# A change to a kernel

A Trainium2 kernel in raw Bass. Each change is traced through the code before it is run; then its result is given, and at the end why.

## The kernel

This version passes the check below. Parts that the changes do not touch are left out, as marked.

~~~python
from contextlib import ExitStack
import concourse.bass as bass
from concourse import mybir
F32 = mybir.dt.float32
BF16 = mybir.dt.bfloat16
I16 = mybir.dt.int16
I32 = mybir.dt.int32
ALU = mybir.AluOpType
ACT = mybir.ActivationFunctionType
AX_X = mybir.AxisListType.X
P = 128
N = 12500
E = 212500
H = 256
NH, HD = 8, 32
NRBF = 64
EPS = 1e-5
BUCKETS = -(-N // P)
NPAD = BUCKETS * P
LAST_ROWS = N - (BUCKETS - 1) * P
SHIFT = 7
COLS = E // P
TAIL = E - COLS * P
GC = 8
GROUPS = -(-(COLS + 1) // GC)
CPAD = GROUPS * GC
BODY = 16
BODIES = GROUPS // BODY
LASTG = GROUPS - 1
LASTC = COLS - LASTG * GC
RING = 4
NOBUCKET = 200
CHUNKS = ((0, 1), (1, 3), (3, 7), (7, 11), (11, 13))
TMAX = 512
RB = 16
QB = 4
IDS = BUCKETS + 2
VBUCKETS = 62
PAIR_SHIFT = 12
PAIR = 1 << PAIR_SHIFT
NB = 9
BATCHES = -(-BUCKETS // NB)
LASTB = BUCKETS - (BATCHES - 1) * NB
TILE_SLOTS = (3, 4, 6, 7, 9, 10, 12, 13, 14)
UNIT = 2 * P
USHIFT = 8
DEPTH = 8
UNITS = -(-((E + BUCKETS * (UNIT - 1)) // UNIT) // DEPTH) * DEPTH
SLOTS = UNITS * UNIT
FULL = E // UNIT
REC = H + 4
R_CUT, R_DST, R_LOC = H, H + 1, H + 2
TAB = 3 * H
ZROWS = 16
ZPIECES = UNIT // ZROWS
KVDEPTH = 4
MDEPTH = 4
LAG = 3
QLAG = 1
BANKS = 4
NG = 7
NGROUPS = BUCKETS // NG
QC = 7
QCHUNKS = BUCKETS // QC
QAHEAD = 4
def build(nc, x, src, dst, rbf, weight, w1, b1, w2, b2, ln_w, ln_b, wq, bq, wk, bk, wv, bv, wo, bo, gate, out):
    recs = nc.dram_tensor("records", [SLOTS, REC], F32).ap()
    table = nc.dram_tensor("kvx_table", [NPAD, TAB], F32).ap()
    queries = nc.dram_tensor("query_table", [NPAD, H], F32).ap()
    base = nc.dram_tensor("x_plus_h", [NPAD, H], F32).ap()
    with ExitStack() as ctx:
        def sb(name, shape, dt, stack=ctx):
            return stack.enter_context(nc.sbuf_tensor(name, shape, dt))
        def sem(name):
            return ctx.enter_context(nc.semaphore(name))
# ... lines 76 to 79 left out
        prep(nc, sem, x, src, dst, rbf, weight, w1, b1, w2, b2, ln_w, ln_b, wq, bq, wk, bk, wv, bv, wo, bo,
             gate, recs, table, queries, base, ident, iota1, wos, unit_bucket)
        aggr = sb("aggr", [P, BUCKETS + QLAG, H], F32)
        edges(nc, sem, recs, table, queries, ident, iota1, unit_bucket, aggr)
        finish(nc, sem, base, out, ident, wos, aggr)
def prep(nc, sem, x, src, dst, rbf, weight, w1, b1, w2, b2, ln_w, ln_b, wq, bq, wk, bk, wv, bv, wo, bo,
         gate, recs, table, queries, base, ident, iota1, wos, unit_bucket):
    with ExitStack() as st:
        def sb(name, shape, dt=F32):
            return st.enter_context(nc.sbuf_tensor(name, shape, dt))
        def ps(name, shape, dt=F32):
            return st.enter_context(nc.psum_tensor(name, shape, dt))
# ... lines 92 to 108 left out
        both = sb("both", [P, VBUCKETS // 2])
# ... lines 110 to 163 left out
        equal = eq[:].rearrange("p a t -> p (a t)")
        rT_ps = ps("rT_ps", [P, 4 * P])
        hid_ps = [ps(f"hid_ps{h}", [P, 4 * P]) for h in range(2)]
        w_ps = [ps(f"w_ps{k}", [P, 2, H]) for k in range(2)]
        tq_ps = ps("tq_ps", [P, 4 * P])
        kv_ps = ps("kv_ps", [P, 4 * P])
        cs_ps = ps("cs_ps", [P, TMAX])
        rank_ps = [hid_ps[0][:], hid_ps[1][:], w_ps[0][:].rearrange("p a f -> p (a f)"), w_ps[1][:].rearrange("p a f -> p (a f)")]
        s = {n: sem("a_" + n) for n in (
# ... lines 173 to 184 left out
        NPAR = 16 * 17
        SEGMENTS = ((0, 1), (1, 2), (2, 3), (3, 7), (7, 9), (9, 10), (10, 11), (11, 12), (12, 13))
        def bodies(eng, body):
            for lo, hi in SEGMENTS:
                if hi - lo == 1:
                    body(lo, lo)
                else:
                    with eng.Fori(lo, hi) as i:
                        body(i, lo)
        def tiles_of(batch):
            return LASTB if batch == BATCHES - 1 else NB
        block = st.enter_context(nc.Block())
        @block.sync
        def _(sp):
            sp.wait_ge(s["filled"], 3)
            for to, of, loaded in ((src_i, src, "src_loaded"), (dst_i, dst, "edges_loaded"), (wgt, weight, "edges_loaded")):
                sp.dma_start(to[:, 0:COLS], of[0:COLS * P].rearrange("(p t) -> p t", p=P)).then_inc(s[loaded], 16)
                sp.dma_start(to[0:TAIL, COLS:COLS + 1], of[COLS * P:E].rearrange("(p t) -> p t", t=1)).then_inc(s[loaded], 16)
            for to, of in ((w1d[0:NRBF, :], w1), (w1d[NRBF:P, :], w1),
                           (w2s[:], w2.rearrange("(c p) n -> p c n", p=P)), (wos[:], wo.rearrange("(c p) n -> p c n", p=P)),
                           (wqs[:], wq.rearrange("(c p) n -> p c n", p=P)),
                           (wkvs[:, :, 0:H], wk.rearrange("(c p) n -> p c n", p=P)),
                           (wkvs[:, :, H:2 * H], wv.rearrange("(c p) n -> p c n", p=P)),
                           (lnw_b[:], ln_w.partition_broadcast(P)), (lnb_b[:], ln_b.partition_broadcast(P)),
                           (b2b[:], b2.partition_broadcast(P)), (gate_b[:], gate.partition_broadcast(P)),
                           (b1t[:, 0:1], b1[0:P].rearrange("(p a) -> p a", a=1)), (b1t[:, 1:2], b1[P:H].rearrange("(p a) -> p a", a=1)),
                           (bq_b[:], bq.partition_broadcast(P)), (bkv_b[:, 0:H], bk.partition_broadcast(P)),
                           (bkv_b[:, H:2 * H], bv.partition_broadcast(P)), (bo_b[:], bo.partition_broadcast(P))):
                sp.dma_start(to, of).then_inc(s["params_loaded"], 16)
            sp.wait_ge(s["consts"], 2)
            sp.dma_start(recs[FULL * UNIT:, :].rearrange("(u n s) f -> u n (s f)", n=ZPIECES, s=ZROWS),
                         zero[0:UNITS - FULL, :].unsqueeze(1).to_broadcast([UNITS - FULL, ZPIECES, ZROWS * REC])).then_inc(s["zeros_stored"], 16)
            def load(g, q, turned):
                if turned is not None:
                    sp.wait_ge(s["rbf_turned"], turned)
                of = rbf_v[:, g * GC:(g + 1) * GC, :] if isinstance(g, int) else rbf_v[:, bass.ds(g * GC, GC), :]
                sp.dma_start(rbf_in[:, q].rearrange("p (c f) -> p c f", c=GC), of).then_inc(rbf_loaded[q], 16)
            sp.wait_ge(s["filled"], 4)
            for q in range(RING):
                load(q, q, None)
            with sp.Fori(1, GROUPS // RING - 1) as i:
                for q in range(RING):
                    load(i * RING + q, q, i * RING + q - RING + 1)
            for q in range(RING - 1):
                load(LASTG - RING + 1 + q, q, LASTG - 2 * RING + 2 + q)
            sp.wait_ge(s["rbf_turned"], LASTG - RING + 1)
            last_in = rbf_in[:, RING - 1].rearrange("p (c f) -> p c f", c=GC)
            sp.dma_start(last_in[:, 0:LASTC, :], rbf_v[:, LASTG * GC:COLS, :]).then_inc(rbf_loaded[RING - 1], 16)
            sp.dma_start(last_in[0:TAIL, LASTC, :], rbf[COLS * P:E, :]).then_inc(rbf_loaded[RING - 1], 16)
        @block.gpsimd
        def _(pool):
            pool.memset(src_i[:, COLS:CPAD], NOBUCKET << SHIFT).then_inc(s["filled"], 1)
            pool.memset(dst_i[:, COLS:CPAD], 0).then_inc(s["filled"], 1)
            pool.memset(wgt[:, COLS:CPAD], 0.0).then_inc(s["filled"], 1)
            pool.memset(rbf_in[:, RING - 1, :], 0.0).then_inc(s["filled"], 1)
            pool.iota(ids[:, :], [[1, IDS]], base=0, channel_multiplier=0, allow_small_or_imprecise_dtypes=True).then_inc(s["consts"], 1)
            pool.memset(zero, 0.0).then_inc(s["consts"], 1)
            pool.memset(ident[:, :], 0.0).then_inc(s["consts"], 1)
            pool.memset(ones_f[:, :], 1.0).then_inc(s["consts"], 1)
            pool.memset(zero98[:, :], 0.0).then_inc(s["consts"], 1)
            pool.memset(mhalf[:, :], -0.5).then_inc(s["consts"], 1)
            pool.iota(iota1[:, :], [[1, P]], base=1, channel_multiplier=0, allow_small_or_imprecise_dtypes=True).then_inc(s["consts"], 1)
            pool.iota(piece[:, :], [[1, ZPIECES]], base=0, channel_multiplier=0, allow_small_or_imprecise_dtypes=True).then_inc(s["consts"], 1)
            pool.iota(unit_no, [[1, UNITS]], base=0, channel_multiplier=0, allow_small_or_imprecise_dtypes=True).then_inc(s["consts"], 1)
            pool.wait_ge(s["consts"], 9)
            pool.affine_select(out=ident[:, :], in_=ident[:, :], compare_op=ALU.not_equal, fill=1.0, base=0,
                               pattern=[[-1, P]], channel_multiplier=1).then_inc(s["consts"], 1)
            pool.affine_select(out=tri_f[:, :], in_=ones_f[:, :], compare_op=ALU.is_gt, fill=0.0, base=0,
                               pattern=[[1, P]], channel_multiplier=-1).then_inc(s["consts"], 1)
            pool.memset(single[:, 0:P - 1], 0.0)
            pool.memset(single[:, P:], 0.0)
            pool.memset(single[:, P - 1:P], 1.0).then_inc(s["single_ready"], 1)
            pool.memset(meta[:, :, 3], 0.0).then_inc(s["meta_ready"], 1)
            pool.wait_ge(s["edges_loaded"], 16 * 4)
            pool.tensor_copy(meta[:, :, 0], wgt).then_inc(s["meta_ready"], 1)
            pool.wait_ge(s["zeros_stored"], 16)
            pool.wait_ge(s["ends_ready"], 1)
            for c in range(ZPIECES):
                pool.indirect_dma_start(pieces, bass.IndirectOffsetOnAxis(ap=last_piece[:, c:c + 1], axis=0),
                                        zero[0:BUCKETS, :], None, bounds_check=UNITS * ZPIECES - 1, oob_is_err=False).then_inc(s["tails_zeroed"], 16)
            pool.wait_ge(s["tails_zeroed"], 16 * ZPIECES)
            def power(i, lo, h):
                n = tiles_of(lo)
                pool.wait_ge(s["ve_done"], i * 2 + h + 1)
                pool.tensor_tensor(r0[:, h, 0:n], ve[:, h, 0:n], mhalf[:, 0:n], ALU.pow).then_inc(s["pow_done"], 1)
            def scatter(g, k):
                q = k % RING
                pool.wait_ge(s["w_out"], g * 4 + 4)
                pool.wait_ge(s["placed"], g + 1)
                pool.sem_inc(s["placed_waited"], 1)
                tail = isinstance(g, int) and g == LASTG
                for t in range(LASTC if tail else GC):
                    pool.indirect_dma_start(recs, bass.IndirectOffsetOnAxis(ap=slot_i[:, q, t:t + 1], axis=0),
                                            rows[:, q, t, :], None).then_inc(scattered[q], 16)
                if tail:
                    pool.indirect_dma_start(recs, bass.IndirectOffsetOnAxis(ap=slot_i[0:TAIL, q, LASTC:LASTC + 1], axis=0),
                                            rows[0:TAIL, q, LASTC, :], None).then_inc(s["tail_stored"], 16)
            def body(i, lo):
                for k in range(BODY):
                    if lo < BATCHES and k in (2, 10):
                        power(i, lo, (2, 10).index(k))
                    scatter(i * BODY + k, k)
            bodies(pool, body)
            pool.wait_ge(s["tail_stored"], 16)
            for q in range(RING):
                pool.wait_ge(scattered[q], 16 * (GC * (GROUPS // RING) - (GC - LASTC) * (q == RING - 1)))
        @block.vector
        def _(dve):
            steps = [0]
            def link(ins):
                steps[0] += 1
                ins.then_inc(s["v"], 1)
                dve.wait_ge(s["v"], steps[0])
# ... lines 298 to 311 left out
            def tally(m, q):
                dve.scalar_tensor_tensor(equal[:, q * CPAD:(q + 1) * CPAD], pair, ids[:, bass.ds(m, 1)], worth, ALU.is_equal, ALU.mult,
                                         accum_out=both[:, bass.ds(m, 1)]).then_inc(s["tallied"], 1)
            tally(0, 0)
            tally(1, 1)
# ... lines 317 to 352 left out
            def compare(b, m, chunk, nth):
                lo, hi = CHUNKS[chunk]
                if m == 0 and not (isinstance(nth, int) and nth == 0):
                    dve.wait_ge(s["settled"], nth)
                c0, T = lo * BODY * GC, (hi - lo) * BODY * GC
                dve.tensor_scalar(eq[:, m, 0:T], bucket[:, c0:c0 + T], ids[:, bass.ds(b, 1)], None, ALU.is_equal).then_inc(s["compared"], 1)
            def count_up(b, m, chunk, nth):
                lo, hi = CHUNKS[chunk]
                T = (hi - lo) * BODY * GC
                dve.wait_ge(s["compared"], nth + 1)
                if not (isinstance(nth, int) and nth == 0):
                    dve.wait_ge(s["settled"], nth)
                dve.tensor_tensor_scan(cs_ps[:, 0:T], eq[:, m, 0:T], eq[:, m, 0:T], run[:, bass.ds(b, 1)], ALU.add, ALU.max).then_inc(s["scanned"], 1)
            def settle(b, m, chunk, nth):
                lo, hi = CHUNKS[chunk]
                c0, T = lo * BODY * GC, (hi - lo) * BODY * GC
                dve.wait_ge(s["scanned"], nth + 1)
                dve.sem_inc(s["scan_waited"], 1)
                dve.copy_predicated(pos[:, c0:c0 + T], eq[:, m, 0:T].bitcast(I16), cs_ps[:, 0:T])
                dve.tensor_copy(run[:, bass.ds(b, 1)], cs_ps[:, T - 1:T]).then_inc(s["settled"], 1)
            def row_equal(n):
                if n > 1:
                    dve.wait_ge(s["row_counted"], n - 1)
                    dve.wait_ge(s["row_prod"], (n - 1) * (RB // QB))
                dve.tensor_tensor(eqT[:, n % 2], bucketT[:, n * RB:(n + 1) * RB].unsqueeze(2).to_broadcast([P, RB, BUCKETS]),
                                  ids[:, 0:BUCKETS].unsqueeze(1).to_broadcast([P, RB, BUCKETS]), ALU.is_equal).then_inc(s["row_eq"], 1)
            def row_pick(n):
                if n > 1:
                    dve.wait_ge(s["row_summed"], n - 1)
                for c in range(RB // QB):
                    dve.wait_ge(s["row_ranked"], n * (RB // QB) + c + 1)
                    of = rank_ps[c][:, 0:QB * BUCKETS].rearrange("p (r b) -> p r b", r=QB)
                    dve.tensor_tensor(prod[:, n % 2, c * QB:(c + 1) * QB], eqT[:, n % 2, c * QB:(c + 1) * QB], of, ALU.mult).then_inc(s["row_prod"], 1)
            def row_sum(n):
                dve.wait_ge(s["row_prod"], (n + 1) * (RB // QB))
                dve.tensor_reduce(posT[:, n * RB:(n + 1) * RB], prod[:, n % 2], AX_X, ALU.add).then_inc(s["row_summed"], 1)
            BLOCKS = P // RB
# ... lines 390 to 407 left out
            HU = UNITS // 2
# ... lines 409 to 471 left out
            def tables(i, lo, t):
                c = (i - 1) * NB + t
                dve.wait_ge(s["kv_done"], c + 1)
                if t == 0 and lo > 1:
                    dve.wait_ge(s["q_stored"], i * 16 - 16)
                dve.tensor_tensor(kvx[:, t, 0:2 * H], kv_ps[:, 0:2 * H], bkv_b[:], ALU.add).then_inc(s["kv_out"], 1)
                dve.wait_ge(s["q_done"], c + 1)
                dve.tensor_tensor(qf[:, t, :], tq_ps[:, H:2 * H], bq_b[:], ALU.add).then_inc(s["q_out"], 1)
# ... lines 480 to 512 left out
        def _(pe):
            pe.wait_ge(s["tallied"], VBUCKETS // 2 + 1)
            pe.wait_ge(s["consts"], 11)
            pe.matmul(kv_ps[:, 0:BUCKETS], ones_f[:], count[:], start=True, stop=True)
            pe.matmul(tq_ps[:, 0:BUCKETS], tri_f[:], count[:], start=True, stop=True).then_inc(s["totals"], 1)
            pe.wait_ge(s["chunk_out"], 2)
            pe.transpose(cs_ps[:, P:2 * P], chunk_f, ident[:]).then_inc(s["chunk_turned"], 1)
# ... lines 520 to 523 left out
            HU = UNITS // 2
            pe.wait_ge(s["unit_ready"], 2)
            for k, to in enumerate((kv_ps, tq_ps)):
                m = pe.matmul(to[0:1, 0:HU], ones_f[0:BUCKETS, 0:1], unit_no[:, k * HU:(k + 1) * HU], start=True, stop=True)
            m.then_inc(s["units_found"], 1)
            pe.wait_ge(s["single_ready"], 1)
            for n in range(P // RB):
                pe.wait_ge(s["row_eq"], n + 1)
                for c in range(RB // QB):
                    if n:
                        pe.wait_ge(s["row_prod"], (n - 1) * (RB // QB) + c + 1)
                    pe.matmul(rank_ps[c][:, 0:QB * BUCKETS], tri_inc[:], eqT[:, n % 2, c * QB:(c + 1) * QB].rearrange("p r b -> p (r b)"),
                              start=True, stop=False, skip_group_check=True)
                    for r in range(QB):
                        p = n * RB + c * QB + r
                        m = pe.matmul(rank_ps[c][:, r * BUCKETS:(r + 1) * BUCKETS], ident[:, p:p + 1].to_broadcast([P, P]), run[:, 0:BUCKETS],
                                      start=False, stop=(r == QB - 1), skip_group_check=True)
                    m.then_inc(s["row_ranked"], 1)
                for r in range(RB):
                    p = n * RB + r
                    m = pe.matmul(cs_ps[:, 2 * P:2 * P + BUCKETS], single[:, P - 1 - p:2 * P - 1 - p], eqT[:, n % 2, r], start=(p == 0), stop=(p == P - 1), skip_group_check=True)
                m.then_inc(s["row_counted"], 1)
            pe.wait_ge(s["row_summed"], P // RB)
            pe.transpose(w_ps[1][:, 0, 0:P], posT, ident[:]).then_inc(s["row_turned"], 1)
            pe.wait_ge(s["params_loaded"], NPAR)
            def turn(g, k, i, final):
                pe.wait_ge(rbf_loaded[k % RING], 16 * (GROUPS // RING + 1) if final else (i * (BODY // RING) + k // RING) * 16 + 16)
                if not (isinstance(g, int) and g == 0):
                    pe.wait_ge(s["rT_out"], g)
                for c in range(4):
                    m = pe.transpose(rT_ps[:, c * P:(c + 1) * P], rbf_in[:, k % RING, c * P:(c + 1) * P], ident[:])
                m.then_inc(s["rbf_turned"], 1)
            def hidden(g, k, c):
                if c == 0:
                    pe.wait_ge(s["rT_out"], g + 1)
                if not (isinstance(g, int) and g == 0 and c == 0):
                    pe.wait_ge(s["hid_out"], g * 2 + c)
                for h in range(2):
                    half = slice(h * NRBF, (h + 1) * NRBF)
                    m = pe.matmul(hid_ps[h][:], w1d[half, c * P:(c + 1) * P], rT[half, k % 2, :], start=True, stop=True)
                m.then_inc(s["hid_done"], 1)
            def filters(g, k, j):
                if j == 0:
                    pe.wait_ge(s["hid_out"], g * 2 + 2)
                if not (isinstance(g, int) and g == 0 and j < 2):
                    pe.wait_ge(s["w_out"], g * 4 + j - 1)
                for h in range(2):
                    for c in range(2):
                        m = pe.matmul(w_ps[j % 2][:, h, :], hid[:, k % 2, c, h, j * P:(j + 1) * P], w2s[:, c, :],
                                      start=(h == 0 and c == 0), stop=(c == 1), skip_group_check=True)
                m.then_inc(s["w_done"], 1)
            def node_turn(i, lo, t):
# ... lines 576 to 624 left out
        def _(act):
            def load_x(batch, lo):
                n = tiles_of(lo)
                if lo < BATCHES - 1:
                    rows_x = x[batch * NB * P:(batch + 1) * NB * P, :] if isinstance(batch, int) else x[bass.ds(batch * (NB * P), NB * P), :]
                    act.dma_start(xg[:, 0:n, :], rows_x.rearrange("(t p) f -> p t f", p=P)).then_inc(s["x_loaded"], 16)
                    return
                first = (BATCHES - 1) * NB * P
                whole = (BUCKETS - 1) * P
                act.dma_start(xg[:, 0:n - 1, :], x[first:whole, :].rearrange("(t p) f -> p t f", p=P)).then_inc(s["x_loaded"], 16)
                act.dma_start(xg[0:LAST_ROWS, n - 1, :], x[whole:N, :]).then_inc(s["x_loaded"], 16)
            load_x(0, 0)
            act.wait_ge(s["bucket_ready"], 3)
            def tally(b, q, n):
                if n is not None:
                    act.wait_ge(s["counted"], n)
                act.activation(tallied[:, q * CPAD:(q + 1) * CPAD], bucket[:], ACT.Sign, bias=cut[:, bass.ds(b, 1)],
                               accum_out=above[:, bass.ds(b, 1)]).then_inc(s["counted"], 1)
            for n in range(3):
                tally(VBUCKETS + n, n % 2, n - 1 if n >= 2 else None)
# ... lines 645 to 648 left out
            act.wait_ge(s["params_loaded"], NPAR)
            act.activation(wkvs[:, :, H:2 * H], wkvs[:, :, H:2 * H], ACT.Copy, scale=gate_b[:, 0:1]).then_inc(s["gated"], 1)
            act.activation(bkv_b[:, H:2 * H], bkv_b[:, H:2 * H], ACT.Copy, scale=gate_b[:, 0:1]).then_inc(s["gated"], 1)
            act.wait_ge(s["meta_ready"], 4)
            def evacuate(g, k):
                act.wait_ge(s["rbf_turned"], g + 1)
                if not (isinstance(g, int) and g < 2):
                    act.wait_ge(s["hid_done"], g * 2 - 2)
                act.activation(rT[:, k % 2, :], rT_ps[:], ACT.Copy).then_inc(s["rT_out"], 1)
            def silu(g, k, c):
                act.wait_ge(s["hid_done"], g * 2 + c + 1)
                if c == 0 and not (isinstance(g, int) and g < 2):
                    act.wait_ge(s["w_done"], g * 4 - 4)
                for h in range(2):
                    m = act.activation(hid[:, k % 2, c, h, :], hid_ps[h][:], ACT.Silu, bias=b1t[:, c:c + 1])
                m.then_inc(s["hid_out"], 1)
            def place(g, k, i, lo):
                q = k % RING
                if not (lo == 0 and k < RING):
                    act.wait_ge(scattered[q], (i * (BODY // RING) + k // RING) * (16 * GC))
                act.activation(rows[:, q, :, H:REC], meta[:, bass.ds(g * GC, GC), :], ACT.Copy)
                act.activation(slot_i[:, q, :], pos[:, bass.ds(g * GC, GC)], ACT.Copy, bias=-1.0).then_inc(s["placed"], 1)
            def prepare(i, lo, k):
                n = tiles_of(lo)
                if k == 6:
                    act.wait_ge(s["small"], i * 10 + 5)
                    if lo >= 1:
                        act.wait_ge(s["xn_done"], i)
                if k in (6, 7):
                    for t in range(0, 5) if k == 6 else range(5, n):
                        act.activation(hg[:, t, :], xg[:, t, :], ACT.Relu, bias=nb[:, 0, t:t + 1], scale=rs[:, 0, t:t + 1]).then_inc(s["h_done"], 1)
                if k == 12:
                    act.wait_ge(s["base_done"], i + 1)
                    to = base[bass.ds(i * (NB * P), n * P), :].rearrange("(t p) f -> p t f", p=P)
                    act.dma_start(to, xg[:, 0:n, :]).then_inc(s["base_stored"], 16)
                if k == 13 and lo < BATCHES - 1:
                    act.wait_ge(s["base_stored"], i * 16 + 16)
                    load_x(i + 1, lo + 1)
                if k == 14:
                    act.wait_ge(s["small"], i * 10 + 10)
                if k in (14, 15):
                    for t in range(0, 5) if k == 14 else range(5, n):
                        act.activation(hg[:, t, :], hg[:, t, :], ACT.Identity, bias=nb[:, 1, t:t + 1], scale=rs[:, 1, t:t + 1]).then_inc(s["z_done"], 1)
            def store(i, lo):
                n = tiles_of(lo - 1)
                c = i * NB if lo < BATCHES else BUCKETS
                to = bass.ds((i - 1) * (NB * P), n * P)
                act.wait_ge(s["kv_out"], c)
                act.dma_start(table[to, :].rearrange("(t p) f -> p t f", p=P), kvx[:, 0:n, :]).then_inc(s["table_stored"], 16)
                act.wait_ge(s["q_out"], c)
                act.dma_start(queries[to, :].rearrange("(t p) f -> p t f", p=P), qf[:, 0:n, :]).then_inc(s["q_stored"], 16)
            evacuate(0, 0)
            silu(0, 0, 0)
            silu(0, 0, 1)
            evacuate(1, 1)
            settled = (0, BUCKETS, 2 * BUCKETS, 2 * BUCKETS + 100, 2 * BUCKETS + 200)
            def body(i, lo):
                end = lo == BODIES - 1
                for c, (begun, _) in enumerate(CHUNKS):
                    if lo == begun and c == 0:
                        act.wait_ge(s["first_placed"], 1)
                    elif lo == begun:
                        act.wait_ge(s["settled"], settled[c])
                for k in range(BODY):
                    g = i * BODY + k
                    t = TILE_SLOTS.index(k) if 1 <= lo <= BATCHES and k in TILE_SLOTS[:tiles_of(lo - 1)] else None
                    more, more2 = not (end and k + 1 >= BODY), not (end and k + 2 >= BODY)
                    if more:
                        silu(g + 1, k + 1, 0)
                    place(g, k, i, lo)
                    if more:
                        silu(g + 1, k + 1, 1)
                    if more2:
                        evacuate(g + 2, k + 2)
                    if t is not None:
                        act.wait_ge(s["xnt_ps"], (i - 1) * NB + t + 1)
                        act.activation(xnT[:].rearrange("p k e -> p (k e)"), tq_ps[:, 0:H], ACT.Copy).then_inc(s["xnt_sb"], 1)
                    if lo < BATCHES:
                        prepare(i, lo, k)
                    if k == BODY - 1 and 1 <= lo <= BATCHES:
                        store(i, lo)
            bodies(act, body)
            act.wait_ge(s["base_stored"], 16 * BATCHES)
            act.wait_ge(s["table_stored"], 16 * BATCHES)
            act.wait_ge(s["q_stored"], 16 * BATCHES)
def edges(nc, sem, recs, table, queries, ident, iota1, unit_bucket, aggr):
    with ExitStack() as st:
        def sb(name, shape, dt=F32):
            return st.enter_context(nc.sbuf_tensor(name, shape, dt))
        def ps(name, shape, dt=F32):
            return st.enter_context(nc.psum_tensor(name, shape, dt))
        rec = sb("urec", [P, DEPTH, 2, REC])
        dst_i = sb("udst", [P, DEPTH, 2], I32)
        zeros_bf = sb("uzeros_bf", [P, H], BF16)
        kvx = sb("ukvx", [P, DEPTH, 2, TAB])
        iota_bf = sb("uiota_bf", [P, P], BF16)
        ohb = sb("uonehot_bf", [P, DEPTH, 2, P], BF16)
        ident_bf = sb("uident_bf", [P, P], BF16)
        oh = sb("uonehot", [P, DEPTH, 2, P])
        ohc = sb("uonehot_cut", [P, DEPTH, 2, P])
        ohT = sb("uonehotT", [P, 2, 2, P])
        sc = sb("uscores", [P, 2, 2, NH])
        mx = sb("umax", [P, 2, 2])
        ex = sb("uexp", [P, 2, 2, NH])
        sm = sb("usum", [P, 2, 2])
        rc = sb("urecip", [P, 2, 2])
        turn_ps = [ps(f"turn_ps{k}", [P, 4, P], BF16) for k in range(2)]
        q_ps = [ps(f"uq_ps{k}", [P, 2, H]) for k in range(2)]
        ag_ps = ps("ag_ps", [P, BANKS, 512])
        s = {n: sem("u_" + n) for n in (
            "zeroed", "narrow", "blank", "dst_ready", "dst_waited", "onehot_ready", "cut_ready", "turned", "ohT_ready", "qe_done",
            "qk_done", "phys_done", "scored", "weighted", "max_done", "exp_ready", "recip_done", "share_ready",
            "av_done", "ag_waited", "ag_done", "kept", "q_waited")}
        rec_in = [sem(f"u_rec_in{k}") for k in range(DEPTH)]
        q_in = sem("u_q_in")
        kvx_in = [sem(f"u_kvx_in{k}") for k in range(DEPTH)]
        TURNS = UNITS // DEPTH
        GATHER_AHEAD, SELECT_AHEAD, TURN_AHEAD = 5, 4, 2
        rec_v = recs.rearrange("(u p j) f -> u p j f", p=P, j=2)
        q_v = queries.rearrange("(b p) f -> p b f", p=P)
        ASKING = QCHUNKS - QAHEAD
        def bank(number):
            return ag_ps[:, bass.ds(nc.s_assert_within(number & (BANKS - 1), 0, BANKS - 1, skip_runtime_bounds_check_because="the mask leaves no more"), 1), 0:H].rearrange("p a f -> p (a f)")
        def turns(eng, body, asking=None):
            for k in range(DEPTH):
                body(k, k, 0, True, False)
            begin = 1
            if asking is not None:
                with eng.Fori(1, ASKING) as i:
                    for k in range(DEPTH):
                        asking(i, k)
                        body(i * DEPTH + k, k, i, False, False)
                begin = ASKING
                asking(ASKING, None)
            with eng.Fori(begin, TURNS - 1) as i:
                for k in range(DEPTH):
                    body(i * DEPTH + k, k, i, False, False)
            for k in range(DEPTH):
                body((TURNS - 1) * DEPTH + k, k, TURNS - 1, False, True)
        def ahead(fn, n, u, k, i, first, last):
            if not (last and k + n >= DEPTH):
                fn(u + n, (k + n) % DEPTH, i + (k + n) // DEPTH, first and k + n < DEPTH)
        def behind(fn, n, u, k, i, first):
            if not (first and k < n):
                fn(u - n, (k - n) % DEPTH, i - (k < n), first)
        block = st.enter_context(nc.Block())
        @block.sync
        def _(sp):
            sp.dma_start(aggr[:, QLAG:QLAG + QC, :], q_v[:, 0:QC, :]).then_inc(q_in, 16)
            def ask(i, k):
                if k == 0:
                    sp.wait_ge(q_in, i * 16 + 32)
                    sp.dma_start(aggr[:, bass.ds(i * QC + (QLAG + QAHEAD * QC), QC), :], q_v[:, bass.ds(i * QC + QAHEAD * QC, QC), :]).then_inc(q_in, 16)
            def unit(u, k, i, first, last):
                if not first:
                    sp.wait_ge(s["phys_done"], u - (DEPTH - 1))
                    sp.wait_ge(s["weighted"], u - (DEPTH - 1))
                    sp.wait_ge(s["cut_ready"], u - (DEPTH - 1))
                sp.dma_start(rec[:, k], rec_v[u] if isinstance(u, int) else rec_v[bass.ds(u, 1)].rearrange("a p j f -> p (a j) f")).then_inc(rec_in[k], 16)
                if first and k == DEPTH - 1:
                    sp.wait_ge(q_in, 16)
                    sp.dma_start(aggr[:, QLAG + QC:QLAG + QAHEAD * QC, :], q_v[:, QC:QAHEAD * QC, :]).then_inc(q_in, 16)
                    sp.wait_ge(q_in, 32)
                    sp.dma_start(aggr[:, QLAG + QAHEAD * QC:QLAG + (QAHEAD + 1) * QC, :], q_v[:, QAHEAD * QC:(QAHEAD + 1) * QC, :]).then_inc(q_in, 16)
            turns(sp, unit, ask)
        @block.gpsimd
        def _(pool):
            def gather(u, k, i, first):
                if first:
                    pool.wait_ge(s["blank"], u + 1)
                else:
                    pool.wait_ge(s["ag_done"], u - (DEPTH - 1))
                pool.wait_ge(s["dst_ready"], u + 1)
                pool.sem_inc(s["dst_waited"], 1)
                for j in range(2):
                    pool.indirect_dma_start(kvx[:, k, j, :], None, table,
                                            bass.IndirectOffsetOnAxis(ap=dst_i[:, k, j:j + 1], axis=0),
                                            bounds_check=NPAD - 1, oob_is_err=False).then_inc(kvx_in[k], 16)
            for k in range(GATHER_AHEAD):
                gather(k, k, 0, True)
            def unit(u, k, i, first, last):
                ahead(gather, GATHER_AHEAD, u, k, i, first, last)
            turns(pool, unit)
        @block.scalar
        def _(act):
            def destinations(u, k, i, first):
                act.wait_ge(rec_in[k], i * 16 + 16)
                act.activation(dst_i[:, k, :], rec[:, k, :, R_DST], ACT.Copy, bias=-1.0).then_inc(s["dst_ready"], 1)
            def evacuate(u, k, i, first):
                act.wait_ge(s["turned"], u + 1)
                if not (first and k < 2):
                    act.wait_ge(s["qe_done"], u - 1)
                act.activation(ohT[:, k % 2], turn_ps[k % 2][:, 0:2, :], ACT.Copy).then_inc(s["ohT_ready"], 1)
            def cut_off(u, k, i, first):
                act.wait_ge(s["onehot_ready"], u + 1)
                if not first:
                    act.wait_ge(s["ag_done"], u - (DEPTH - 1))
                for j in range(2):
                    m = act.activation(ohc[:, k, j, :], ohb[:, k, j, :], ACT.Copy, scale=rec[:, k, j, R_CUT:R_CUT + 1])
                m.then_inc(s["cut_ready"], 1)
            def share(u, k, i, first):
                act.wait_ge(s["recip_done"], u + 1)
                for j in range(2):
                    m = act.activation(oh[:, k, j, :], ohb[:, k, j, :], ACT.Copy, scale=rc[:, k % 2, j:j + 1])
                m.then_inc(s["share_ready"], 1)
            def exponent(u, k, i, first):
                q = k % 2
                act.wait_ge(s["max_done"], u + 1)
                if not (first and k < 2):
                    act.wait_ge(s["av_done"], u - 1)
                for j in range(2):
                    m = act.activation(ex[:, q, j, :], sc[:, q, j, :], ACT.Exp, bias=mx[:, q, j:j + 1], accum_out=sm[:, q, j:j + 1])
                m.then_inc(s["exp_ready"], 1)
            def keep(u, b):
                if isinstance(u, int) and u == 0:
                    act.wait_ge(s["zeroed"], 2)
                else:
                    act.wait_ge(s["ag_done"], u)
                    act.wait_ge(s["kept"], u)
                act.activation(aggr[:, bass.ds(b, 1), :].rearrange("p a f -> p (a f)"), bank(b + (BANKS - 1)), ACT.Copy).then_inc(s["kept"], 1)
            for k in range(GATHER_AHEAD):
                destinations(k, k, 0, True)
            bucket_of = [None] * DEPTH
            for k in range(TURN_AHEAD):
                evacuate(k, k, 0, True)
                cut_off(k, k, 0, True)
            def unit(u, k, i, first, last):
                if k == 0:
                    _, bucket_of[:] = nc.values_load_multi_w_load_instructions(
                        unit_bucket[0:1, 1:DEPTH + 1] if first else unit_bucket[0:1, bass.ds(u + 1, DEPTH)],
                        engines=[mybir.EngineType.Activation], min_val=0, max_val=BUCKETS - 1,
                        skip_runtime_bounds_check_because="the table was clamped to the last bucket where it was written")
                ahead(evacuate, TURN_AHEAD, u, k, i, first, last)
                ahead(cut_off, TURN_AHEAD, u, k, i, first, last)
                ahead(destinations, GATHER_AHEAD, u, k, i, first, last)
                behind(share, 2, u, k, i, first)
                exponent(u, k, i, first)
                if not (first and k < LAG):
                    keep(u - LAG, bucket_of[k])
            turns(act, unit)
            share(UNITS - 2, DEPTH - 2, TURNS - 1, False)
            share(UNITS - 1, DEPTH - 1, TURNS - 1, False)
            _, rest = nc.values_load_multi_w_load_instructions(unit_bucket[0:1, UNITS + 1:UNITS + 1 + DEPTH], engines=[mybir.EngineType.Activation], min_val=0, max_val=BUCKETS - 1,
                        skip_runtime_bounds_check_because="the table was clamped to the last bucket where it was written")
            for n in range(LAG):
                keep(UNITS - LAG + n, rest[n])
            act.wait_ge(s["ag_done"], UNITS)
            act.activation(aggr[:, QLAG + BUCKETS - 1, :], ag_ps[:, (BUCKETS - 1) % BANKS, 0:H], ACT.Copy).then_inc(s["kept"], 1)
        @block.tensor
        def _(pe):
            def turn(u, k, i, first):
                pe.wait_ge(s["onehot_ready"], u + 1)
                if not (first and k < 2):
                    pe.wait_ge(s["ohT_ready"], u - 1)
                for j in range(2):
                    m = pe.transpose(turn_ps[k % 2][:, j, :], ohb[:, k, j, :], ident_bf[:])
                m.then_inc(s["turned"], 1)
            def query(u, k, b, first):
                pe.wait_ge(s["ohT_ready"], u + 1)
                if not (first and k < 2):
                    pe.wait_ge(s["qk_done"], u - 1)
                for j in range(2):
                    m = pe.matmul(q_ps[k % 2][:, j, :], ohT[:, k % 2, j, :], aggr[:, bass.ds(b + QLAG, 1), :].rearrange("p a f -> p (a f)"), start=(j == 0), stop=True, skip_group_check=True)
                m.then_inc(s["qe_done"], 1)
            def aggregate(u, k, former, b, begin):
                if isinstance(u, int) and u == 0:
                    pe.wait_ge(s["zeroed"], 2)
                elif not (isinstance(u, int) and u < 3):
                    pe.wait_ge(s["kept"], u - 2)
                pe.wait_ge(s["cut_ready"], u + 1)
                pe.wait_ge(s["phys_done"], u + 1)
                pe.sem_inc(s["ag_waited"], 1)
                pe.matmul(ag_ps[:, 0, 0:H] if former is None else bank(former + 1), zeros_bf[:, 0:P], zeros_bf[:], start=True, stop=True, skip_group_check=True)
                to = bank(b)
                for j in range(2):
                    pe.matmul(to, ohc[:, k, j, :], kvx[:, k, j, 2 * H:3 * H], start=False, stop=False, skip_group_check=True)
                pe.wait_ge(s["av_done"], u + 1)
                pe.wait_ge(s["share_ready"], u + 1)
                for j in range(2):
                    m = pe.matmul(to, oh[:, k, j, :], kvx[:, k, j, H:2 * H], start=False, stop=(j == 1), skip_group_check=True)
                m.then_inc(s["ag_done"], 1)
            for k in range(TURN_AHEAD):
                turn(k, k, 0, True)
            pe.wait_ge(q_in, 16)
            query(0, 0, 0, True)
            near = [None] * (DEPTH + LAG + 2)
            def unit(u, k, i, first, last):
                ahead(turn, TURN_AHEAD, u, k, i, first, last)
                if k == 0:
                    _, near[:] = nc.values_load_multi_w_load_instructions(
                        unit_bucket[0:1, 0:DEPTH + LAG + 2] if first else unit_bucket[0:1, bass.ds(u, DEPTH + LAG + 2)],
                        engines=[mybir.EngineType.PE], min_val=0, max_val=BUCKETS - 1,
                        skip_runtime_bounds_check_because="the table was clamped to the last bucket where it was written")
                if first and k == QC - 1:
                    pe.wait_ge(q_in, 32)
                if not (last and k + 1 >= DEPTH):
                    query(u + 1, (k + 1) % DEPTH, near[k + LAG + 2], first and k + 1 < DEPTH)
                if not (first and k < LAG):
                    aggregate(u - LAG, (k - LAG) % DEPTH, None if first and k == LAG else near[k], near[k + 1], first)
            def asked(i, k):
                if k == DEPTH - 2:
                    pe.wait_ge(q_in, i * 16 + 32)
                    pe.sem_inc(s["q_waited"], 1)
                elif k is None:
                    pe.wait_ge(q_in, ASKING * 16 + 32)
                    pe.sem_inc(s["q_waited"], 1)
            turns(pe, unit, asked)
            _, rest = nc.values_load_multi_w_load_instructions(unit_bucket[0:1, UNITS:UNITS + DEPTH], engines=[mybir.EngineType.PE], min_val=0, max_val=BUCKETS - 1,
                        skip_runtime_bounds_check_because="the table was clamped to the last bucket where it was written")
            for n in range(LAG):
                aggregate(UNITS - LAG + n, DEPTH - LAG + n, rest[n], rest[n + 1], False)
        @block.vector
        def _(dve):
            def select(u, k, i, first):
                dve.wait_ge(rec_in[k], i * 16 + 16)
                if not first:
                    dve.wait_ge(s["cut_ready"], u - (DEPTH - 1))
                    dve.wait_ge(s["share_ready"], u - (DEPTH - 1))
                    dve.wait_ge(s["turned"], u - (DEPTH - 1))
                for j in range(2):
                    m = dve.tensor_scalar(ohb[:, k, j, :], iota_bf[:], rec[:, k, j, R_LOC:R_LOC + 1], None, ALU.is_equal)
                m.then_inc(s["onehot_ready"], 1)
            def query_key(u, k, i, first):
                q = k % 2
                dve.wait_ge(s["qe_done"], u + 1)
                dve.wait_ge(kvx_in[k], i * 32 + 32)
                dve.tensor_tensor(kvx[:, k, :, 0:H], q_ps[q][:], kvx[:, k, :, 0:H], ALU.mult).then_inc(s["qk_done"], 1)
            def physical(u, k, i, first):
                dve.tensor_tensor(kvx[:, k, :, 2 * H:3 * H], rec[:, k, :, 0:H], kvx[:, k, :, 2 * H:3 * H], ALU.mult).then_inc(s["phys_done"], 1)
            def score(u, k, i, first):
                q = k % 2
                dve.wait_ge(s["qk_done"], u + 1)
                if not (first and k < 2):
                    dve.wait_ge(s["exp_ready"], u - 1)
                dve.tensor_reduce(sc[:, q], kvx[:, k, :, 0:H].rearrange("p j (h d) -> p j h d", h=NH), AX_X, ALU.add).then_inc(s["scored"], 1)
            def weigh(u, k, i, first):
                q = k % 2
                dve.wait_ge(s["scored"], u + 1)
                dve.scalar_tensor_tensor(sc[:, q], sc[:, q], float(HD) ** -0.5, rec[:, k, :, R_CUT:R_CUT + 1].to_broadcast([P, 2, NH]), ALU.mult, ALU.mult).then_inc(s["weighted"], 1)
            def maximum(u, k, i, first):
                q = k % 2
                dve.wait_ge(s["weighted"], u + 1)
                dve.tensor_reduce(mx[:, q], sc[:, q], AX_X, ALU.max, negate=True).then_inc(s["max_done"], 1)
            def invert(u, k, i, first):
                q = k % 2
                dve.wait_ge(s["exp_ready"], u + 1)
                if not (first and k < 2):
                    dve.wait_ge(s["share_ready"], u - 1)
                dve.reciprocal(rc[:, q], sm[:, q]).then_inc(s["recip_done"], 1)
            def attend(u, k, i, first):
                q = k % 2
                dve.wait_ge(s["exp_ready"], u + 1)
                dve.tensor_tensor(kvx[:, k, :, H:2 * H].rearrange("p j (h d) -> p j h d", h=NH),
                                  kvx[:, k, :, H:2 * H].rearrange("p j (h d) -> p j h d", h=NH),
                                  ex[:, q].unsqueeze(3).to_broadcast([P, 2, NH, HD]), ALU.mult).then_inc(s["av_done"], 1)
            dve.tensor_copy(ident_bf[:], ident[:]).then_inc(s["narrow"], 1)
            dve.tensor_copy(iota_bf[:], iota1[:]).then_inc(s["narrow"], 1)
            for k in range(GATHER_AHEAD):
                dve.memset(kvx[:, k], 0.0).then_inc(s["blank"], 1)
            dve.wait_ge(s["narrow"], 2)
            for k in range(SELECT_AHEAD):
                select(k, k, 0, True)
            dve.memset(zeros_bf[:], 0.0).then_inc(s["zeroed"], 1)
            dve.memset(ag_ps[:], 0.0).then_inc(s["zeroed"], 1)
            for k in range(GATHER_AHEAD, DEPTH):
                dve.memset(kvx[:, k], 0.0).then_inc(s["blank"], 1)
            def unit(u, k, i, first, last):
                query_key(u, k, i, first)
                physical(u, k, i, first)
                ahead(select, SELECT_AHEAD, u, k, i, first, last)
                score(u, k, i, first)
                behind(invert, 1, u, k, i, first)
                weigh(u, k, i, first)
                maximum(u, k, i, first)
                behind(attend, 1, u, k, i, first)
            turns(dve, unit)
            U = UNITS
# ... lines 1026 to 1028 left out
def finish(nc, sem, base, out, ident, wos, aggr):
    with ExitStack() as st:
        def sb(name, shape, dt=F32):
            return st.enter_context(nc.sbuf_tensor(name, shape, dt))
        def ps(name, shape, dt=F32):
            return st.enter_context(nc.psum_tensor(name, shape, dt))
# ... lines 1035 to 1037 left out
        ot = sb("fout", [P, 2, NG, H])
        t_ps = [ps(f"ft_ps{k}", [P, 4, P]) for k in range(2)]
        o_ps = [ps(f"fo_ps{k}", [P, 512]) for k in range(2)]
        s = {n: sem("f_" + n) for n in ("copied", "turned", "turned_out", "projected", "summed")}
        base_in = [sem(f"f_base_in{k}") for k in range(2)]
# ... lines 1043 to 1045 left out
        PAIRS = NGROUPS // 2
        block = st.enter_context(nc.Block())
        def pairs(eng, body):
            for q in range(2):
                body(q, q, 0, True, False)
            with eng.Fori(1, PAIRS - 1) as i:
                for q in range(2):
                    body(i * 2 + q, q, i, False, False)
            for q in range(2):
                body(NGROUPS - 2 + q, q, PAIRS - 1, False, True)
        @block.sync
        def _(sp):
            def store(g, q):
                sp.wait_ge(s["summed"], g * NG + NG)
                to = out_v[g] if isinstance(g, int) else out_v[bass.ds(g, 1)].rearrange("a p t f -> p (a t) f")
                sp.dma_start(to, ot[:, q]).then_inc(stored[q], 16)
            def group(g, q, i, first, last):
                if not first:
                    store(g - 2, q)
                of = base_v[g] if isinstance(g, int) else base_v[bass.ds(g, 1)].rearrange("a p t f -> p (a t) f")
                sp.dma_start(bs[:, q], of).then_inc(base_in[q], 16)
            pairs(sp, group)
            store(NGROUPS - 2, 0)
            sp.wait_ge(s["summed"], BUCKETS)
            whole = (BUCKETS - 1) * P
            sp.dma_start(out[(NGROUPS - 1) * NG * P:whole, :].rearrange("(t p) f -> p t f", p=P), ot[:, 1, 0:NG - 1, :]).then_inc(stored[1], 16)
            sp.dma_start(out[whole:N, :], ot[0:LAST_ROWS, 1, NG - 1, :]).then_inc(stored[1], 16)
            sp.wait_ge(stored[0], 16 * PAIRS)
            sp.wait_ge(stored[1], 16 * (PAIRS + 1))
        @block.scalar
        def _(act):
            def group(g, q, i, first, last):
                for t in range(NG):
                    b = (q * NG + t) % 2
                    act.wait_ge(s["turned"], g * NG + t + 1)
                    if not (first and q * NG + t < 2):
                        act.wait_ge(s["projected"], g * NG + t - 1)
                    act.activation(agT[:, b], t_ps[b][:, 0:2, :], ACT.Copy).then_inc(s["turned_out"], 1)
            pairs(act, group)
        @block.tensor
        def _(pe):
            def transposed(g, q, t, first):
                b = (q * NG + t) % 2
                if t == 0:
                    pe.wait_ge(s["copied"], g + 1)
                if not (first and q * NG + t < 2):
                    pe.wait_ge(s["turned_out"], g * NG + t - 1)
                for c in range(2):
                    m = pe.transpose(t_ps[b][:, c, :], ag[:, q, t, c * P:(c + 1) * P], ident[:])
                m.then_inc(s["turned"], 1)
            def group(g, q, i, first, last):
                if first and q == 0:
                    transposed(0, 0, 0, True)
                for t in range(NG):
                    b = (q * NG + t) % 2
                    if t + 1 < NG:
                        transposed(g, q, t + 1, first)
                    elif not (last and q == 1):
                        transposed(g + 1, 1 - q, 0, first and q == 0)
                    pe.wait_ge(s["turned_out"], g * NG + t + 1)
                    if not (first and q * NG + t < 2):
                        pe.wait_ge(s["summed"], g * NG + t - 1)
                    for c in range(2):
                        m = pe.matmul(o_ps[b][:, 0:H], agT[:, b, c, :], wos[:, c, :], start=(c == 0), stop=(c == 1))
                    m.then_inc(s["projected"], 1)
            pairs(pe, group)
        @block.vector
        def _(dve):
            def copy(g, q, first):
                if not first:
                    dve.wait_ge(s["turned"], g * NG - NG)
                of = aggr[:, QLAG + g * NG:QLAG + (g + 1) * NG, :] if isinstance(g, int) else aggr[:, bass.ds(g * NG + QLAG, NG), :]
                dve.tensor_copy(ag[:, q], of).then_inc(s["copied"], 1)
            def group(g, q, i, first, last):
                if first and q == 0:
                    copy(0, 0, True)
                if not (last and q == 1):
                    copy(g + 1, 1 - q, first and q == 0)
                dve.wait_ge(base_in[q], i * 16 + 16)
                if not first:
                    dve.wait_ge(stored[q], i * 16)
                for t in range(NG):
                    b = (q * NG + t) % 2
                    dve.wait_ge(s["projected"], g * NG + t + 1)
                    dve.tensor_tensor(ot[:, q, t, :], o_ps[b][:, 0:H], bs[:, q, t, :], ALU.add).then_inc(s["summed"], 1)
            pairs(dve, group)
_INS = ["x", "src", "dst", "edge_attr_64", "edge_weight", "L0_gnn_w1", "L0_gnn_b1", "L0_gnn_w2", "L0_gnn_b2", "L0_gnn_ln_w",
        "L0_gnn_ln_b", "L0_gnn_wq", "L0_gnn_bq", "L0_gnn_wk", "L0_gnn_bk", "L0_gnn_wv", "L0_gnn_bv", "L0_gnn_wo", "L0_gnn_bo",
        "L0_gnn_gate"]
def kernel(**inputs):
# ... lines 1136 to 1141 left out
    for name in _INS:
        a = _np.ascontiguousarray(inputs[name])
        arrays[f"in_{name}"] = a
        args.append(nc.dram_tensor(f"in_{name}", a.shape, _mybir.dt.from_np(a.dtype), kind="ExternalInput").ap())
    args.append(nc.dram_tensor("out", (N, H), F32, kind="ExternalOutput").ap())
# ... lines 1147 to 1150 left out
~~~

## The check

Each version is built for the chip and then run in the instruction-level simulator with its race detector on. The run must end, and the outputs must be finite and agree with the reference within bounds. A version can fail by a data race, a semaphore race, a deadlock, NaN or inf, wrong values, a read of memory that it has not written, or a refusal by the build. The simulator fills memory that was never written with NaN and refuses most reads of bytes that still belong to an earlier tile. The race detector takes semaphore waits and drains, with what follows from them, as order. Queue order serves between TensorE's matmuls and transposes, except in the row-tile case below; on another engine it does not order a compute instruction's write after an earlier compute instruction's read, whatever the distance. It also counts as data races, when nothing orders them, two engines on one PSUM bank and 32-partition quadrant, reads included; two matmuls from different row tiles of one tiling mode into one bank and quadrant; and two Pool instructions in which different Q7 cores both read or both write the same 16 partitions, the cores being counted from each operand's start partition. A wait on an engine's compute instruction covers its earlier compute instructions. Most reads of SBUF or PSUM bytes last written under another tensor's name are refused, padding included.

## Change 1, to the kernel above

~~~diff
--- before.py
+++ after.py
@@ -739,6 +739,7 @@
             return st.enter_context(nc.psum_tensor(name, shape, dt))
         rec = sb("urec", [P, DEPTH, 2, REC])
         dst_i = sb("udst", [P, DEPTH, 2], I32)
+        TURNED = 4
         zeros_bf = sb("uzeros_bf", [P, H], BF16)
         kvx = sb("ukvx", [P, DEPTH, 2, TAB])
         iota_bf = sb("uiota_bf", [P, P], BF16)
@@ -746,7 +747,7 @@
         ident_bf = sb("uident_bf", [P, P], BF16)
         oh = sb("uonehot", [P, DEPTH, 2, P])
         ohc = sb("uonehot_cut", [P, DEPTH, 2, P])
-        ohT = sb("uonehotT", [P, 2, 2, P])
+        ohT = sb("uonehotT", [P, TURNED, 2, P])
         sc = sb("uscores", [P, 2, 2, NH])
         mx = sb("umax", [P, 2, 2])
         ex = sb("uexp", [P, 2, 2, NH])
@@ -763,7 +764,7 @@
         q_in = sem("u_q_in")
         kvx_in = [sem(f"u_kvx_in{k}") for k in range(DEPTH)]
         TURNS = UNITS // DEPTH
-        GATHER_AHEAD, SELECT_AHEAD, TURN_AHEAD = 5, 4, 2
+        GATHER_AHEAD, SELECT_AHEAD, CUT_AHEAD, TURN_AHEAD = 5, 4, 2, 3
         rec_v = recs.rearrange("(u p j) f -> u p j f", p=P, j=2)
         q_v = queries.rearrange("(b p) f -> p b f", p=P)
         ASKING = QCHUNKS - QAHEAD
@@ -836,9 +837,9 @@
                 act.activation(dst_i[:, k, :], rec[:, k, :, R_DST], ACT.Copy, bias=-1.0).then_inc(s["dst_ready"], 1)
             def evacuate(u, k, i, first):
                 act.wait_ge(s["turned"], u + 1)
-                if not (first and k < 2):
-                    act.wait_ge(s["qe_done"], u - 1)
-                act.activation(ohT[:, k % 2], turn_ps[k % 2][:, 0:2, :], ACT.Copy).then_inc(s["ohT_ready"], 1)
+                if not (first and k < TURNED):
+                    act.wait_ge(s["qe_done"], u - (TURNED - 1))
+                act.activation(ohT[:, k % TURNED], turn_ps[k % 2][:, 0:2, :], ACT.Copy).then_inc(s["ohT_ready"], 1)
             def cut_off(u, k, i, first):
                 act.wait_ge(s["onehot_ready"], u + 1)
                 if not first:
@@ -871,7 +872,8 @@
             bucket_of = [None] * DEPTH
             for k in range(TURN_AHEAD):
                 evacuate(k, k, 0, True)
-                cut_off(k, k, 0, True)
+                if k < CUT_AHEAD:
+                    cut_off(k, k, 0, True)
             def unit(u, k, i, first, last):
                 if k == 0:
                     _, bucket_of[:] = nc.values_load_multi_w_load_instructions(
@@ -879,7 +881,7 @@
                         engines=[mybir.EngineType.Activation], min_val=0, max_val=BUCKETS - 1,
                         skip_runtime_bounds_check_because="the table was clamped to the last bucket where it was written")
                 ahead(evacuate, TURN_AHEAD, u, k, i, first, last)
-                ahead(cut_off, TURN_AHEAD, u, k, i, first, last)
+                ahead(cut_off, CUT_AHEAD, u, k, i, first, last)
                 ahead(destinations, GATHER_AHEAD, u, k, i, first, last)
                 behind(share, 2, u, k, i, first)
                 exponent(u, k, i, first)
@@ -908,7 +910,7 @@
                 if not (first and k < 2):
                     pe.wait_ge(s["qk_done"], u - 1)
                 for j in range(2):
-                    m = pe.matmul(q_ps[k % 2][:, j, :], ohT[:, k % 2, j, :], aggr[:, bass.ds(b + QLAG, 1), :].rearrange("p a f -> p (a f)"), start=(j == 0), stop=True, skip_group_check=True)
+                    m = pe.matmul(q_ps[k % 2][:, j, :], ohT[:, k % TURNED, j, :], aggr[:, bass.ds(b + QLAG, 1), :].rearrange("p a f -> p (a f)"), start=(j == 0), stop=True, skip_group_check=True)
                 m.then_inc(s["qe_done"], 1)
             def aggregate(u, k, former, b, begin):
                 if isinstance(u, int) and u == 0:
~~~

### Trace

1. The hunks, in order.
 - H1 adds the constant `TURNED = 4` in `edges`.
 - H2 gives `ohT` four slots in place of two.
 - H3 sets `CUT_AHEAD, TURN_AHEAD = 2, 3`; TURN_AHEAD was 2, and PE and ACT both use it.
 - H4 makes `evacuate` write `ohT[:, k % TURNED]` and wait on `qe_done` for u - 3.
 - H5 keeps the ACT prologue's `cut_off` at two units while `evacuate` runs three.
 - H6 uses CUT_AHEAD for `cut_off` in ACT's unit.
 - H7 makes `query` read `ohT[:, k % TURNED]`.
 - PSUM `turn_ps` (two buffers), `q_ps` and `ag_ps` keep their shapes.

2. Names and space. `TURNED` is bound before the tensors and before the closures that use it. `ohT` goes from 2*2*128*4 = 2048 to 4096 bytes per partition. In the edge phase: rec 16640, kvx 49152, ohb 4096, oh and ohc 8192 each, ohT 4096, small tensors about 1400, aggr 99*1024 = 101376. That is about 193 KB in bytes, plus ident, iota1, wos and unit_bucket, roughly 7 KB if their shapes are the natural ones. The total is near 200000 against the about 208 KiB that the Trainium skill's SBUF page gives as usable, so more than 10 KB remains.

3. Slot agreement for ohT. DEPTH is 8, and 8 % 4 = 0, so k % 4 equals u % 4 for every unit. Writer and reader use the same expression. Unit 8 arrives as k = 0, slot 0; unit 9 as slot 1. No index disagrees.

4. Can `evacuate` overwrite a slot that `query` still reads? The wait is `act.wait_ge(s["qe_done"], u - (TURNED - 1))`, skipped only when `first and k < TURNED`. Unit 4 waits for 1, that is query(0), the last reader of slot 0. At first-trip k = 5, `ahead` passes u = 8, k = 0 and first = False, so it waits for 5, query(4). In a middle trip u = 400 waits for 397, query(396). The last, 927, waits for 924, query(923). Each value names exactly the previous user of the slot. In the other direction, query(u) waits `ohT_ready` for u + 1. Closed.

5. turn_ps still has two buffers while turns run three ahead. Does turn(2) overwrite turn_ps[0] too soon? `if not (first and k < 2): pe.wait_ge(s["ohT_ready"], u - 1)` makes turn(2) wait for 1, evacuate(0). turn(3) waits for 2, and turn(u) always for evacuate(u-2). Evacuating u-1 beside turn(u) uses the other buffer, a pairing that already occurred in the former schedule with the same declarations. ACT reads `turn_ps[k % 2]` after `turned` reaches u + 1. The data is ordered.

6. Does the prologue deadlock? PE issues turn(0), turn(1), then turn(2), which needs onehot_ready 3 and ohT_ready 1. DVE selects four units in its prologue, waiting only on rec_in and on `narrow`, which its own earlier copies raise. ACT runs evacuate(0), cut_off(0), evacuate(1), cut_off(1), evacuate(2), after five `destinations` that need only rec_in. evacuate(0) needs turned 1, already issued before turn(2). Then evacuate(2) needs turned 3. PE proceeds to `q_in` and query(0). No cycle.

7. Does the steady state deadlock? PE unit w begins with turn(w+3), needing select(w+3), which DVE issues in unit w-1. That select comes after query_key(w-1), which needs query(w-1) from PE unit w-2. Its own waits are rec_in, whose load waits for work of unit w-5, and cut_off(w-5), share(w-5) and turn(w-5). share(w-5) sits in ACT unit w-3, behind evacuate(w), which needs turn(w) from PE unit w-3. All are earlier.
 ACT unit w needs turn(w+3), at the head of PE unit w. Its share(w-2) needs invert(w-2) of DVE unit w-1, which needs exponent(w-2) of ACT unit w-2. Its exponent(w) needs DVE unit w, hence query(w) in PE unit w-1, and select(w+4), which needs share(w-4) in ACT unit w-2.
 PE's aggregate(w-3) needs share(w-3) from ACT unit w-1, whose evacuate(w+2) needs turn(w+2) from PE unit w-1. With w = 4: turn(7), DVE unit 3, ACT unit 2's earlier work; nothing points forward.

8. The last trip. `ahead` drops turns and evacuates at k = 5, 6, 7 on both engines, since both use 3; unit 927 is turned and evacuated at k = 4. `cut_off` drops at k = 6, 7, so unit 927 is cut at k = 5. Counts match: 928 each.

9. Moving evacuate earlier weakens implied order. Formerly query(w+1) in PE unit w waited on an evacuate in ACT unit w-1, implying keep(w-5) was done; now that evacuate is in ACT unit w-2, so only keep(w-6) is implied. Does `aggregate` lean on the lost unit? Its zeroing matmul writes bank(f + 1), f being the bucket of unit w-4. A keep(v) reads bank(b(v) - 1), the same bank when b(v) = f - 2. With consecutive buckets the latest such v is w-6. The explicit line `pe.wait_ge(s["kept"], u - 2)` with u = w-3 asks for w-5 keeps, covering keep(w-6). Keeps w-5 and w-4 read banks f-2 or f-1 (or f-3-like only if a bucket had no unit, and roughly 2168 edges fall in each bucket). Correction: 212500 / 98 is about 2168 edges on even spread; buckets hold several units, so adjacent units do not skip. The order is carried by `kept`.

10. ACT also knows one less of `qe_done`. Who depended on that? keep(u-3) overwrites aggr slot b, the queries of bucket b-1, last read by query of unit u-4 or earlier. It waits `ag_done` for u - 3, aggregate(u-4), which PE issued after that query; a wait on a compute instruction covers the engine's earlier compute instructions. The rec reload by SP waits phys_done u - 7, itself behind query_key and qe_done. dst_i reuse in destinations(u+5) follows exponent(u-1), which rests on DVE's kvx_in wait. None used evacuate's wait.

11. `cut_off` and `share`. cut_off stays two ahead with `ag_done` u - 7 for ohc. share has no ag_done wait of its own for oh; in ACT unit u+2, cut_off(u+4) precedes it and waits ag_done u - 3, far past aggregate(u-8). select rewrites ohb only after cut_ready, share_ready and turned for u - 8, so the earlier turn reads safely.

12. Semaphores. `turned`, `ohT_ready` and `qe_done` each have one incrementing engine working in order, and every wait is a minimum on that count. rec_in waits of ACT still precede the cut_off on which SP relies.

13. Weighing: no place fails. The riskiest new access is the write to `ohT[:, k % TURNED]`, closed by the `qe_done` wait of u - 3; next is the loosened PE-to-keep order, closed by the `kept` wait. The forecast is that the version passes.

Verdict before the run: it passes the check (chance of passing: 90 in 100).

### Result

The version passed the check.

## Why change 1 passed

A near version failed with a data race:

~~~text
PsumBankConflict: PSUM bank conflict (core 0): Activation READ(turn_ps) and the earlier PE WRITE(turn_ps) both use PSUM bank 0, partitions 0-31, and nothing orders them: the earlier instruction is PE instruction #5880 and engine Activation is only synchronized with PE instructions through #5878.
Prior Instruction I-21316 :  PE Matmult out=[dt.bfloat16@turn_ps_set+384:[[1024, 128], [1, 128]]] in=[dt.bfloat16@uident_bf_set:[[128, 128], [1, 128]], dt.bfloat16@uonehot_bf_set+384:[[2048, 128], [1, 128]]] start_tensor_calc=True stop_tensor_calc=True is_transpose=True tile_size=(128, 128) tile_position=(0, 0)  update:S[u_turned]++1
[cut]
~~~

From that version to this one:

~~~diff
--- before.py
+++ after.py
@@ -754,5 +754,5 @@
         sm = sb("usum", [P, 2, 2])
         rc = sb("urecip", [P, 2, 2])
-        turn_ps = ps("turn_ps", [P, TURNED, 2, P], BF16)
+        turn_ps = [ps(f"turn_ps{k}", [P, 4, P], BF16) for k in range(2)]
         q_ps = [ps(f"uq_ps{k}", [P, 2, H]) for k in range(2)]
         ag_ps = ps("ag_ps", [P, BANKS, 512])
@@ -840,5 +840,5 @@
                 if not (first and k < TURNED):
                     act.wait_ge(s["qe_done"], u - (TURNED - 1))
-                act.activation(ohT[:, k % TURNED], turn_ps[:, k % TURNED], ACT.Copy).then_inc(s["ohT_ready"], 1)
+                act.activation(ohT[:, k % TURNED], turn_ps[k % 2][:, 0:2, :], ACT.Copy).then_inc(s["ohT_ready"], 1)
             def cut_off(u, k, i, first):
                 act.wait_ge(s["onehot_ready"], u + 1)
@@ -901,8 +901,8 @@
             def turn(u, k, i, first):
                 pe.wait_ge(s["onehot_ready"], u + 1)
-                if not (first and k < TURNED):
-                    pe.wait_ge(s["ohT_ready"], u - (TURNED - 1))
+                if not (first and k < 2):
+                    pe.wait_ge(s["ohT_ready"], u - 1)
                 for j in range(2):
-                    m = pe.transpose(turn_ps[:, k % TURNED, j, :], ohb[:, k, j, :], ident_bf[:])
+                    m = pe.transpose(turn_ps[k % 2][:, j, :], ohb[:, k, j, :], ident_bf[:])
                 m.then_inc(s["turned"], 1)
             def query(u, k, b, first):
~~~

The rule is the checker's and the PSUM page's: a TensorE write and a ScalarE read may not meet in one bank and quadrant, even at different bytes.

After the change turns run three ahead, and `turn(u+1)` can still overlap `evacuate(u)`: besides `onehot_ready`, `turn(u)` waits only `pe.wait_ge(s["ohT_ready"], u - 1)`, which names `evacuate(u-2)`. The line that keeps this harmless is the untouched `turn_ps = [ps(f"turn_ps{k}", [P, 4, P], BF16) for k in range(2)]` with index `k % 2`: neighbouring units use separate tensors. Each is 1024 bytes per partition; that each has its own bank is not printed but follows from the pass. `ohT` has four slots, each reused only after `qe_done` reaches `u - (TURNED - 1)`, which names the previous reader.

The near version declared `[P, TURNED, 2, P]` BF16: 4·2·128·2 = 2048 bytes, exactly one bank for all four slots. Its prior instruction writes at element 384, and reads `uonehot_bf` at 384: k = 1, j = 1. That is the second transpose of a unit in slot 1, PE #5880; the ACT side is ordered only through #5878, likely `evacuate(0)` after `turn(0)`. Its slots were distinct and its `qe_done` wait for `ohT` was the same. Its `ohT_ready` wait in `turn` was looser, `u - (TURNED - 1)`, but neither version's wait orders `turn(u+1)` after `evacuate(u)`, so the shared bank is what failed.

On a chip. No chip run of this version is shown, and a pass in the simulator leaves that open.

The trace in hindsight. The forecast was right. Step 4 decided `ohT`: units 4, 8, 400 and 927 wait for 1, 5, 397 and 924, each the previous reader of the slot. Step 5 decided `turn_ps`, but stopped at "uses the other buffer" and the former schedule; it never asked whether two 1024-byte tensors share a bank, the point on which the near version failed. The pass settles that doubt. Step 9 leans on an even spread of edges and on no bucket lacking a unit, neither of which is printed; the `kept` wait it names is unchanged by the edit. Step 2 guessed shapes from left-out lines.

To carry over. When TensorE is made to run further ahead of a ScalarE evacuation, count the bytes of the PSUM buffers per bank: distinct slots inside one 2 KiB bank and quadrant do not let the two engines overlap, separate banks do.
